# A change to a kernel

A Trainium2 kernel in raw Bass. Each change is traced through the code before it is run; then its result is given, and at the end why.

## The inputs

The reference program's inputs, by name, type and shape:

~~~text
x: float32 [32, 128, 128]
ctx_2048: float32 [32, 128, 256]
L0_attn_attn_mask: int32 [2, 256]
L0_attn_W_q: float32 [16, 128, 64]
L0_attn_W_k: float32 [16, 128, 64]
L0_attn_W_v: float32 [16, 128, 64]
L0_attn_W_o: float32 [16, 64, 128]
L0_attn_b_q: float32 [16, 64]
L0_attn_b_k: float32 [16, 64]
L0_attn_b_v: float32 [16, 64]
L0_attn_b_o: float32 [128]
L0_attn_ln_w: float32 [128]
L0_attn_ln_b: float32 [128]
L0_xattn_w_qkv: float32 [384, 128]
L0_xattn_w_proj: float32 [128, 128]
L0_xattn_b_proj: float32 [128]
L0_ffn_gate_w: float32 [8, 128]
L0_ffn_gate_proj_w: float32 [8, 256, 128]
L0_ffn_up_proj_w: float32 [8, 256, 128]
L0_ffn_down_proj_w: float32 [8, 128, 256]
~~~

## The kernel

This version passes the check below. Parts that the changes do not touch are left out, as marked.

~~~python
from contextlib import ExitStack
import concourse.bass as bass
from concourse import mybir
F32 = mybir.dt.float32
BF16 = mybir.dt.bfloat16
F16 = mybir.dt.float16
I32 = mybir.dt.int32
ALU = mybir.AluOpType
ACT = mybir.ActivationFunctionType
AX_X = mybir.AxisListType.X
P = 128
NB = 32
# ... lines 13 to 20 left out
UNITS = 4
ROWS = 32
SHIFT = 16.0
X2_SCALE = 16.0
W2_SCALE = 16.0
QKV_SCALE = X2_SCALE * W2_SCALE
KEYS2 = 2 * P
NE = 8
# ... lines 29 to 47 left out
NORM_SCALE = 256.0
W_SCALE = 256.0
H_SCALE = 16.0
Z_SCALE = 4.0
# ... lines 52 to 67 left out
def run_batches(eng, first, last, body, steps, after={}):
# ... lines 69 to 85 left out
def build(nc, x, ctx, W_q, W_k, W_v, W_o, b_q, b_k, b_v, b_o, ln_w, ln_b, w_qkv, w_proj, b_proj,
          gate_w, gate_proj_w, up_proj_w, down_proj_w, out):
    es = ExitStack()
    with es:
        def sb(name, shape, dt=F32):
            return es.enter_context(nc.sbuf_tensor(name, shape, dt))
# ... lines 92 to 100 left out
        ident = sb("ident", [P, P])
# ... lines 102 to 157 left out
        xT_hi = sb("xT_hi", [P, P], F16)
        xT_lo = sb("xT_lo", [P, P], F16)
        wqR_hi = sb("wqR_hi", [P, 4, 4, 4, E2], F16)
        wqR_lo = sb("wqR_lo", [P, 4, 4, 4, E2], F16)
        wkR_hi = sb("wkR_hi", [P, 4, 4, 4, E2], F16)
        wkR_lo = sb("wkR_lo", [P, 4, 4, 4, E2], F16)
        w2_hi = sb("w2_hi", [P, 3, P], F16)
        w2_lo = sb("w2_lo", [P, 3, P], F16)
        k_bias = sb("k_bias", [P, 1])
        keys4 = sb("keys4", [P, H, 4, E2], F16)
        q_sub = sb("q_sub", [P, 4, P], F16)
        k_sub = sb("k_sub", [P, 4, P], F16)
        q_part = sb("q_part", [P, 2, 4, P], F16)
        q_shifted = sb("q_shifted", [P, 2, 4, P], F16)
        kT2 = sb("kT2", [P, 3, 4, KEYS2], F16)
        va = sb("va", [P, 3, 2, H, ROWS])
        nmax2 = sb("nmax2", [P, 2, 4, 4])
        padded = sb("padded", [P, 4, 4, ROWS], F16)
        zn = sb("zn", [P, H, E2])
# ... lines 177 to 184 stand in the diff
        gates = sb("gates", [P, 6, NE])
        rt_e = sb("rt_e", [P, 6, NE])
        rt_a = sb("rt_a", [P, 6])
        rt_b = sb("rt_b", [P, 6])
        pair_sum = sb("pair_sum", [P, 6])
        pair_inv = sb("pair_inv", [P, 6])
        total = sb("total", [P, NB])
        topw = sb("topw", [P, NB, TOPK])
        chosen_b = sb("chosen_b", [P, NB, TOPK, NE], BF16)
# ... lines 194 to 196 left out
        slot = sb("slot", [P, NB, TOPK], I32)
        xg = sb("xg", [P, 2, 2, CAPACITY], F16)
# ... lines 199 to 202 left out
        hidden = va[:, :, :, :, :].rearrange("p a k h r -> p (a k h r)").bitcast(F16).rearrange(
# ... lines 204 to 211 left out
        ps = [es.enter_context(nc.psum_tensor(f"ps{i}", [P, 512], F32)) for i in range(8)]
# ... lines 213 to 241 left out
        sa_residual = sem("sa_residual")
        ca_stats = sem("ca_stats"); ca_mean_var = sem("ca_mean_var"); ca_var_eps = sem("ca_var_eps")
        ca_rstd = sem("ca_rstd")
        ca_bias_added = sem("ca_bias_added"); ca_norm = sem("ca_norm")
        ca_context_values = sem("ca_context_values")
        ca_xT_in_bank = sem("ca_xT_in_bank"); ca_xT_high = sem("ca_xT_high"); ca_xT_taken = sem("ca_xT_taken"); high_weights_ready = sem("high_weights_ready")
        ca_context_keys = sem("ca_context_keys"); ca_context_high = sem("ca_context_high")
        ca_keys_in_bank = sem("ca_keys_in_bank"); ca_keys_taken = sem("ca_keys_taken")
        ca_q_in_bank = sem("ca_q_in_bank"); ca_q_subgh = sem("ca_q_subgh"); ca_q_packed = sem("ca_q_packed")
        ca_k_in_bank = sem("ca_k_in_bank"); ca_k_subgh = sem("ca_k_subgh"); ca_k_packed = sem("ca_k_packed")
        ca_v_in_bank = sem("ca_v_in_bank"); ca_v_taken = sem("ca_v_taken")
# ... lines 253 to 257 left out
        ca_inverse_sums = sem("ca_inverse_sums"); ca_normalised = sem("ca_normalised")
        ca_zT_in_bank = sem("ca_zT_in_bank"); ca_zT_taken = sem("ca_zT_taken")
        ca_output = sem("ca_output"); ca_residual = sem("ca_residual")
        ff_stats = sem("ff_stats"); ff_mean_var = sem("ff_mean_var"); ff_var_eps = sem("ff_var_eps")
        ff_rstd = sem("ff_rstd")
        ff_norm = sem("ff_norm"); ff_xT_in_bank = sem("ff_xT_in_bank"); ff_xT_taken = sem("ff_xT_taken")
        ff_x_high = sem("ff_x_high"); ff_x_split = sem("ff_x_split")
        logits_in_bank = sem("logits_in_bank"); logits_taken = sem("logits_taken")
        logits_shifted = sem("logits_shifted"); gates_exp = sem("gates_exp"); routing_step = sem("routing_step")
        chosen_ready = sem("chosen_ready"); ranks_in_bank = sem("ranks_in_bank"); ranks_taken = sem("ranks_taken")
# ... lines 268 to 281 left out
        def _(sp):
# ... lines 283 to 291 left out
            sp.dma_start(raw_s[0:NE, 4, :], gate_w).then_inc(raw_s_loaded, 16)
            sp.dma_start(x_all[:, 4:NB, :], xr[:, 4:NB, :]).then_inc(x_rest_loaded, 16)
# ... lines 294 to 296 left out
            for k in range(TOPK):
                sp.dma_start(y_part[k].rearrange("(p j) d -> p j d", p=P),
                             blank[:, 0:D].bitcast(F32).unsqueeze(1).to_broadcast([P, NB, D])).then_inc(y_zeroed, 16)
# ... lines 300 to 309 left out
            sp.wait_ge(sa_z_in_bank, HALVES * NB)
# ... lines 311 to 326 left out
            sp.wait_ge(rows_scattered, 16 * NB * TOPK)
# ... lines 328 to 341 left out
        def _(pool):
            nc.gpsimd.memset(ident[:, :], 0.0).then_inc(const_filled, 1)
# ... lines 344 to 356 left out
            nc.gpsimd.iota(rev_i[:, :], pattern=[[-1, NE]], base=NE, channel_multiplier=0).then_inc(const_ready, 1)
# ... lines 358 to 363 left out
            nc.gpsimd.tensor_copy(ident_b[:, :], ident[:, :]).then_inc(const_ready, 1)
            nc.gpsimd.tensor_copy(ident_h[:, :], ident[:, :]).then_inc(const_ready, 1)
            def self_attention(b, parity, valid, steps):
                for g in steps:
                    if g == 3 and valid(2):
# ... lines 369 to 375 left out
                        nc.gpsimd.tensor_tensor(xT_lo[:, :], xT[:, :], xT_hi[:, :], ALU.subtract).then_inc(sa_x_low, 1)
                    off, u, _ = back(b, parity, g, 1, G1)
                    if valid(off):
# ... lines 379 to 381 left out
                        nc.gpsimd.tensor_tensor(pr, pr, bcast(rinv[:, u, :], P), ALU.mult).then_inc(sa_probs, 1)
                    if valid(2):
                        n = b + 2
                        if g == 0:
                            pool.wait_ge(sa_mean_var, n + 1)
                            pool.sem_inc(alone)
                            nc.gpsimd.tensor_scalar(ve[:, 0:1], mv[:, 0, 1:2], 1.0 + EPS, EPS ** 2,
                                                    ALU.mult, ALU.add).then_inc(sa_var_eps, 1)
# ... lines 390 to 397 left out
            def cross_attention(b, parity, valid, steps):
                for g in steps:
                    if g == 0 and valid(1):
                        n = b + 1
                        pool.wait_ge(context_loaded, 16 * n + 16)
                        if valid(-2):
                            pool.wait_ge(ca_values_applied, UNITS * (b - 2) + UNITS)
# ... lines 405 to 408 left out
                    if g == 1 and valid(-3):
# ... lines 410 to 412 left out
                        nc.gpsimd.tensor_scalar(ve[:, 3:4], mv[:, 3, 1:2], EPS, NORM_SCALE ** -2,
                                                ALU.add, ALU.mult).then_inc(ff_var_eps, 1)
                        pool.wait_ge(ff_var_eps, n + 1)
                        nc.gpsimd.tensor_tensor(rstd[:, 3:4], ve[:, 3:4], neg_half[:, :], ALU.pow).then_inc(ff_rstd, 1)
                        pool.wait_ge(ff_rstd, n + 1)
                        if n > 0:
                            pool.wait_ge(ff_xT_in_bank, n)
# ... lines 420 to 426 stand in the diff
                        nc.gpsimd.tensor_scalar(ve[:, 2:3], mv[:, 2, 1:2], EPS, None, ALU.add).then_inc(ca_var_eps, 1)
                        pool.wait_ge(ca_var_eps, n + 1)
                        nc.gpsimd.tensor_tensor(rstd[:, 2:3], ve[:, 2:3], neg_half[:, :], ALU.pow).then_inc(ca_rstd, 1)
                        pool.wait_ge(ca_rstd, n + 1)
                        if valid(1):
                            pool.wait_ge(ca_xT_in_bank, n)
                        nc.gpsimd.tensor_scalar(xn2[:, :], x_all[:, n, :], mv[:, 2, 0:1], rstd[:, 2:3],
                                                ALU.subtract, ALU.mult).then_inc(ca_norm, 1)
                    if g == 3 and valid(-3):
                        m = b - 3
                        pool.wait_ge(ff_norm, m + 1)
                        pool.sem_inc(alone)
                        nc.gpsimd.tensor_copy(rows_hi[:, m, :], xn3[:, :]).then_inc(ff_x_high, 1)
                        pool.wait_ge(ff_x_high, m + 1)
                        nc.gpsimd.tensor_tensor(rows_lo[:, m, :], xn3[:, :], rows_hi[:, m, :],
                                                ALU.subtract).then_inc(ff_x_split, 1)
                    if g == 3 and valid(2):
                        n = b + 2
                        pool.wait_ge(context_loaded, 16 * n + 16)
                        if valid(1):
                            pool.wait_ge(ca_keys_in_bank, n)
# ... lines 448 to 452 left out
                        nc.gpsimd.tensor_tensor(keys4[:, :, 1, :], keys, keys4[:, :, 0, :],
                                                ALU.subtract).then_inc(ca_context_keys, 1)
                    if g == 3 and valid(2):
                        n = b + 2
                        pool.wait_ge(ca_norm, n + 1)
# ... lines 458 to 466 left out
            def prepare():
# ... lines 468 to 472 left out
                nc.gpsimd.iota(row_ids, pattern=[[P, NB]], base=0, channel_multiplier=1).then_inc(blank_ready, 1)
# ... lines 474 to 495 left out
        def _(act):
# ... lines 497 to 502 left out
            for i, w in enumerate((wq, wk, wv)):
                act.wait_ge(qkv_loaded[i], 16)
                nc.scalar.activation(w1_hi[:, i, :, :], w[:, :, :], ACT.Copy, scale=W_SCALE).then_inc(w1_high_ready, 1)
            act.wait_ge(wo_loaded, 32)
            nc.scalar.activation(wo_hi[:, :, :], wo[:, :, :], ACT.Copy, scale=W_SCALE).then_inc(wo_high_ready, 1)
            def self_attention(b, parity, valid, steps):
                def copy_transposed(g):
                    off, u, _ = back(b, parity, g, 2, G1)
                    if valid(off):
                        act.wait_ge(sa_pT_in_bank, G1 * (b + off) + u + 1)
                        nc.scalar.copy(probsT[:, u, :], ps[6][:, :]).then_inc(sa_pT_taken, 1)
# ... lines 514 to 521 left out
                for g in steps:
# ... lines 523 to 529 left out
                    if g == 2 and valid(-1):
# ... lines 531 to 533 left out
                        for half in range(HALVES):
                            act.wait_ge(sa_z_in_bank, HALVES * n + half + 1)
                            nc.scalar.activation(zT_hi[:, 4 * half:4 * half + 4, :], ps[half][:, :], ACT.Copy,
                                                 scale=Z_SCALE).then_inc(sa_z_high, 1)
# ... lines 538 to 542 left out
                    if g == 3 and valid(1):
                        n, np_ = b + 1, (parity + 1) % 2
                        for half in range(2):
                            act.wait_ge(sa_projected, 6 * n + 5 + half)
                            nc.scalar.activation(v1[:, np_, 512 * half:512 * half + 512], ps[4 + half][:, :], ACT.Copy,
                                                 scale=1.0 / (X1_SCALE * W_SCALE)).then_inc(sa_v_taken, 1)
            def cross_attention(b, parity, valid, steps):
                near = 6 if valid(0) else 4
                for g in steps:
                    if g == 0 and valid(1):
                        n = b + 1
                        act.wait_ge(ca_q_in_bank, n + 1)
                        nc.scalar.activation(q_sub[:, :, :], ps[near][:, :], ACT.Identity,
                                             scale=low_q[:, 0:1]).then_inc(ca_q_subgh, 1)
                    if g == 0 and valid(-1):
                        n = b - 1
                        act.wait_ge(ca_shift_in_bank, n + 1)
                        nc.scalar.copy(q_shifted[:, n % 2, :, :], ps[5][:, :]).then_inc(ca_shifted, 1)
                    if g == 1 and valid(1):
                        n = b + 1
# ... lines 563 to 585 stand in the diff
                        if t >= 2:
                            act.wait_ge(ca_values_applied, t - 1)
# ... lines 588 to 593 stand in the diff
                        nc.scalar.copy(z_aug, ps[4][:, :]).then_inc(ca_z_taken, 1)
                    if g == 1:
                        for t, b0, n in routed(b, 1):
                            act.wait_ge(logits_shifted, t + 1)
                            nc.scalar.activation(gates[:, 0:n, :], gates[:, 0:n, :], ACT.Exp).then_inc(gates_exp, 1)
            def take_weights(e, part):
# ... lines 600 to 602 left out
                nc.scalar.activation(w_hi[:, e, tiles, :], bank[:, 0:(tiles.stop - tiles.start) * P], ACT.Copy,
                                     scale=W_SCALE).then_inc(weights_high, 1)
            run_batches(act, -1, NB - 2, self_attention, range(G1))
            run_joined(self_attention, cross_attention)
            run_batches(act, 0, NB + 2, cross_attention, range(UNITS))
            for e in range(3):
                peel(cross_attention, NB + 2 + e, range(UNITS))
# ... lines 610 to 619 left out
            for n in range(UNITS_OF_ROWS):
                l, c, e, k, first, tiles = unit_of(n)
                width = tiles * P
                for i in range(HT):
# ... lines 624 to 626 left out
                    nc.scalar.activation(silu[:, n % 2, i, 0:width], ps[i][:, 0:width], ACT.Silu,
                                         scale=1.0 / (NORM_SCALE * W_SCALE)).then_inc(silu_ready, 1)
# ... lines 629 to 635 left out
                nc.scalar.copy(h_hi[:, n % 4, :, 0:width], hT[:, n % 2, :, 0:width]).then_inc(hidden_high, 1)
        @block.vector
        def _(dve):
            dve.wait_ge(ln_transposed, 1)
            nc.vector.tensor_scalar(lnwb[:, :], ps[1][:, 0:2], X1_SCALE, None, ALU.mult).then_inc(ln_ready, 1)
            dve.wait_ge(ln_ready, 1)
            def self_attention(b, parity, valid, steps):
# ... lines 643 to 655 left out
                for g in steps:
                    if g == 3 and valid(2):
# ... lines 658 to 660 left out
                        nc.vector.tensor_scalar(xT[:, :], ps[7][:, 0:P], lnwb[:, 0:1], lnwb[:, 1:2],
                                                ALU.mult, ALU.add).then_inc(sa_xT_taken, 1)
# ... lines 663 to 672 left out
                    if g == 2 and valid(-1):
                        for half in range(HALVES):
                            dve.wait_ge(sa_z_high, HALVES * (b - 1) + half + 1)
                            nc.vector.scalar_tensor_tensor(
                                out=zT_lo[:, 4 * half:4 * half + 4, :], in0=ps[half][:, :].rearrange("p (t q) -> p t q", t=4),
                                scalar=Z_SCALE, in1=zT_hi[:, 4 * half:4 * half + 4, :], op0=ALU.mult,
                                op1=ALU.subtract).then_inc(sa_z_taken, 1)
# ... lines 680 to 695 left out
                    if valid(2):
# ... lines 697 to 705 left out
                        if g == 1:
                            dve.wait_ge(sa_rstd, n + 1)
                            nc.vector.tensor_scalar(xn[:, :], x_all[:, n, :], mv[:, 0, 0:1], rstd[:, 0:1],
                                                    ALU.subtract, ALU.mult).then_inc(sa_norm, 1)
                    if g == 3 and valid(-1):
# ... lines 711 to 713 left out
                        nc.vector.scalar_tensor_tensor(out=x_all[:, n, :], in0=ps[7][:, P:2 * P],
                                                       scalar=1.0 / (Z_SCALE * W_SCALE), in1=x_all[:, n, :],
                                                       op0=ALU.mult, op1=ALU.add).then_inc(sa_residual, 1)
            def prepare():
# ... lines 718 to 722 left out
                for i, w in enumerate((wq, wk, wv)):
                    dve.wait_ge(w1_high_ready, i + 1)
                    nc.vector.scalar_tensor_tensor(out=w1_lo[:, i, :, :], in0=w[:, :, :], scalar=W_SCALE,
                                                   in1=w1_hi[:, i, :, :], op0=ALU.mult,
                                                   op1=ALU.subtract).then_inc(w1_low_ready, 1)
            def prepare_cross():
# ... lines 729 to 734 left out
                for i, f in enumerate((E2 ** -0.5, 1.0, 1.0)):
                    nc.vector.tensor_scalar(w2_hi[:, i, :], wqkvT[:, i, :], f * W2_SCALE, None,
                                            ALU.mult).then_inc(high_weights_ready, 1)
                dve.wait_ge(high_weights_ready, 3)
                for i, f in enumerate((E2 ** -0.5, 1.0, 1.0)):
                    nc.vector.scalar_tensor_tensor(out=w2_lo[:, i, :], in0=wqkvT[:, i, :], scalar=f * W2_SCALE,
                                                   in1=w2_hi[:, i, :], op0=ALU.mult,
                                                   op1=ALU.subtract).then_inc(high_weights_ready, 1)
# ... lines 743 to 750 left out
                nc.vector.scalar_tensor_tensor(out=wo_lo[:, :, :], in0=wo[:, :, :], scalar=W_SCALE, in1=wo_hi[:, :, :],
                                               op0=ALU.mult, op1=ALU.subtract).then_inc(wo_low_ready, 1)
                dve.wait_ge(bv_wo_summed, 1)
                dve.wait_ge(row_biases_loaded, 32)
                nc.vector.tensor_scalar(gateT[:, :], ps[6][:, P:P + NE], 1.0 / NORM_SCALE, None,
                                        ALU.mult).then_inc(raw_s_taken, 1)
# ... lines 757 to 762 left out
                nc.vector.tensor_scalar(k_bias[:, :], jmask[:, 3:4], SHIFT, None, ALU.mult).then_inc(masks_ready, 1)
                dve.wait_ge(masks_ready, 2)
                dve.wait_ge(values_zeroed, 2)
            def pack(dst, part, bank):
                return nc.vector.scalar_tensor_tensor(out=dst, in0=bank, scalar=1.0 / QKV_SCALE, in1=part,
                                                      op0=ALU.mult, op1=ALU.add)
# ... lines 769 to 773 left out
            def shift(t, b0, n):
                own = slice(b0, b0 + n)
                then(nc.vector.reduce_max(rt_a[:, 0:n], logits[:, own, :], AX_X))
                nc.vector.tensor_tensor(gates[:, 0:n, :], logits[:, own, :], bcast(rt_a[:, 0:n], NE),
                                        ALU.subtract).then_inc(logits_shifted, 1)
# ... lines 779 to 806 left out
            def place(t, b0, n):
# ... lines 808 to 818 left out
                then(nc.vector.scalar_tensor_tensor(out=ov, in0=ov, scalar=float(NOWHERE), in1=rk, op0=ALU.mult, op1=ALU.add))
                then(nc.vector.tensor_tensor(ov, ov, chosen_b[:, own, :, :].rearrange("p b k e -> p b (k e)"), ALU.mult))
                then(nc.vector.reduce_sum(slot_f[:, 0:n, :], ov.rearrange("p b (k e) -> p b k e", k=TOPK), AX_X))
                nc.vector.tensor_copy(slot[:, own, :], slot_f[:, 0:n, :]).then_inc(slots_ready, 1)
            def cross_attention(b, parity, valid, steps):
                near = 6 if valid(0) else 4
                for g in steps:
                    if g == 2 and valid(-2):
# ... lines 827 to 829 left out
                        nc.vector.reciprocal(rinv2[:, :], zq[:, :, E2]).then_inc(ca_inverse_sums, 1)
                        dve.wait_ge(ca_inverse_sums, n + 1)
                        nc.vector.tensor_tensor(zn[:, :, :], zq[:, :, 0:E2], bcast(rinv2[:, :], E2),
                                                ALU.mult).then_inc(ca_normalised, 1)
# ... lines 834 to 855 stand in the diff
                        for a in range(2):
                            last = nc.vector.reduce_max(nmax2[:, b % 2, t:t + 2, l + a],
                                                        ps[a][:, :].rearrange("p (t k) -> p t k", t=2), AX_X, negate=True)
                        last.then_inc(ca_max, 1)
                    if g == 0 and valid(1):
# ... lines 861 to 864 left out
                        pack(q_part[:, n % 2, :, :], q_sub[:, :, :],
                             ps[near][:, :].rearrange("p (t q) -> p t q", t=4)).then_inc(ca_q_packed, 1)
                    if g == 0 and valid(-3):
# ... lines 868 to 870 left out
                        nc.vector.tensor_tensor(x_all[:, n, :], ps[7][:, P:2 * P], x_all[:, n, :],
                                                ALU.add).then_inc(ca_residual, 1)
                        dve.wait_ge(ca_residual, n + 1)
# ... lines 874 to 878 left out
                    if g == 0 and valid(2):
                        n = b + 2
                        dve.sem_inc(alone)
                        nc.vector.bn_stats(bst[:, 2, :], x_all[:, n, :]).then_inc(ca_stats, 1)
# ... lines 883 to 893 stand in the diff
                            dve.wait_ge(ca_shift_in_bank, b)
                        nc.vector.tensor_scalar(padded[:, :, :, 24], nmax2[:, b % 2, :, :], 1.0 / SHIFT, None,
                                                ALU.mult).then_inc(ca_max_high, 1)
                        dve.wait_ge(ca_max_high, b + 1)
# ... lines 898 to 903 stand in the diff
                        if g == 3:
                            place(t, b0, n)
                    for t, b0, n in routed(b, 1):
                        if g == 0:
# ... lines 908 to 911 left out
            run_batches(dve, -2, NB - 2, self_attention, range(G1), {-2: prepare, -1: prepare_cross})
            dve.wait_ge(sa_residual, NB - 3)
            run_joined(self_attention, cross_attention)
            dve.wait_ge(sa_residual, NB)
            run_batches(dve, 0, NB + 5, cross_attention, range(UNITS))
            def split_weights(e, part):
# ... lines 918 to 920 left out
                nc.vector.scalar_tensor_tensor(out=w_lo[:, e, tiles, :],
                                               in0=bank[:, 0:(tiles.stop - tiles.start) * P].rearrange("p (c q) -> p c q", q=P),
                                               scalar=W_SCALE, in1=w_hi[:, e, tiles, :], op0=ALU.mult,
                                               op1=ALU.subtract).then_inc(weights_split, 1)
# ... lines 925 to 929 left out
            def weigh_output(n):
# ... lines 931 to 935 left out
                nc.vector.tensor_tensor(y_sb[:, n % YB, 0:tiles, :],
                                        ps[6 + c][:, 0:tiles * D].rearrange("p (j d) -> p j d", d=D),
                                        bcast(weight, D), ALU.mult).then_inc(y_ready, 1)
# ... lines 939 to 946 left out
            for n in range(UNITS_OF_ROWS):
                l, c, e, k, first, tiles = unit_of(n)
                width = tiles * P
                for i in range(HT):
# ... lines 951 to 953 left out
                    nc.vector.scalar_tensor_tensor(out=hT[:, n % 2, i, 0:width], in0=ps[2 + i][:, 0:width],
                                                   scalar=H_SCALE / (NORM_SCALE * W_SCALE), in1=silu[:, n % 2, i, 0:width],
                                                   op0=ALU.mult, op1=ALU.mult).then_inc(hidden_ready, 1)
# ... lines 957 to 963 left out
                nc.vector.tensor_tensor(h_lo[:, n % 4, :, 0:width], hT[:, n % 2, :, 0:width], h_hi[:, n % 4, :, 0:width],
                                        ALU.subtract).then_inc(hidden_split, 1)
# ... lines 966 to 976 left out
        def _(pe):
            def mm(o, l, r, start=True, stop=True, **kw):
                return nc.tensor.matmul(o, l, r, start=start, stop=stop, **kw)
            def self_attention(b, parity, valid, steps):
                for g in steps:
                    if g == 3 and valid(2):
                        pe.wait_ge(sa_norm, b + 3)
                        if valid(-2):
                            pe.wait_ge(sa_residual, b - 1)
                        nc.tensor.transpose(ps[7][:, 0:P], xn[:, :], ident[:, :]).then_inc(sa_xT_in_bank, 1)
# ... lines 987 to 1004 left out
                    if g == 2 and valid(-1):
                        n, before = b - 1, (parity + 1) % 2
                        for half in range(HALVES):
# ... lines 1008 to 1012 left out
                            for i in range(HPG):
                                for a in range(2):
                                    h = 2 * (HPG * half + i) + a
                                    last = mm(ps[half][64 * a:64 * a + 64, i * P:(i + 1) * P],
# ... lines 1017 to 1019 left out
                    off, u, par = back(b, parity, g, 2, G1)
                    if valid(off):
# ... lines 1022 to 1025 left out
                        for i in range(HPG):
                            last = nc.tensor.transpose(ps[6][:, i * P:(i + 1) * P],
                                                       probs[:, u, i * P:(i + 1) * P], ident[:, :])
                        last.then_inc(sa_pT_in_bank, 1)
                    if g == 3 and valid(-1):
                        n = b - 1
                        pe.wait_ge(sa_z_taken, HALVES * n + HALVES)
                        if n == 0:
# ... lines 1034 to 1041 stand in the diff
                                          i == PAIRS - 1 and k == 2)
                        last.then_inc(sa_output, 1)
                    if valid(1) and g < 3:
                        n = b + 1
                        if not valid(0):
# ... lines 1047 to 1049 left out
                        for half in range(2):
# ... lines 1051 to 1055 left out
                            if g < 2:
                                for i in range(4):
                                    pair = 4 * half + i
                                    for k, (w, xs) in enumerate(parts):
# ... lines 1060 to 1075 left out
            def prepare_cross():
# ... lines 1077 to 1080 left out
                nc.tensor.transpose(ps[6][:, P:P + NE], raw_s[0:NE, 4, :], ident[0:NE, 0:NE]).then_inc(raw_s_transposed, 1)
# ... lines 1082 to 1086 left out
            def apply_values(n, u):
                pe.wait_ge(ca_exp, UNITS * n + u + 1)
                if u == 0:
                    pe.wait_ge(ca_context_values, n + 1)
                    pe.wait_ge(ca_v_taken, n + 1)
                    if n > 0:
                        pe.wait_ge(ca_z_taken, n)
                buf = 2 * ((UNITS * n + u) % 2)
                for t in (2 * (u // 2), 2 * (u // 2) + 1):
                    for k in range(2):
                        for a in range(2):
                            l = 2 * (u % 2) + a
                            last = mm(ps[4][ROWS * l:ROWS * l + ROWS, t * P:(t + 1) * P], va[:, n % 3, k, 4 * t + l, :],
                                      probsT[:, buf + a, (2 * (t % 2) + k) * P:(2 * (t % 2) + k + 1) * P],
                                      k == 0, k == 1)
                last.then_inc(ca_values_applied, 1)
            def transposed_scores(n, g):
                t = UNITS * n + g
                if g == 0:
                    pe.wait_ge(ca_shifted, n + 1)
                if t > 0:
                    pe.wait_ge(ca_exp, t)
                for t4 in (2 * (g // 2), 2 * (g // 2) + 1):
                    for k in range(2):
                        for a in range(2):
                            l = 2 * (g % 2) + a
                            r = slice(ROWS * l, ROWS * l + ROWS)
                            at = (2 * (t4 % 2) + k) * P
                            last = mm(ps[2 + a][:, at:at + P], kT2[r, n % 3, t4, k * P:(k + 1) * P],
                                      q_shifted[r, n % 2, t4, :])
                last.then_inc(ca_scores_T, 1)
            def scores(b, g):
                if g == 0:
                    pe.wait_ge(ca_keys_taken, b + 1)
                    pe.wait_ge(ca_k_packed, b + 1)
                    pe.wait_ge(ca_q_packed, b + 1)
                if g > 0 or b > 0:
                    pe.wait_ge(ca_max, UNITS * b + g)
                for i, (t, l) in enumerate(unit_heads(g)):
                    r = slice(ROWS * l, ROWS * l + ROWS)
                    last = mm(ps[i % 2][:, (i // 2) * KEYS2:(i // 2 + 1) * KEYS2], q_part[r, b % 2, t, :],
                              kT2[r, b % 3, t, :])
                last.then_inc(ca_scores, 1)
# ... lines 1130 to 1143 left out
            def transpose_weights(e, part):
# ... lines 1145 to 1147 left out
                if part == 0:
                    for i in range(HT):
                        nc.tensor.transpose(bank[:, i * P:(i + 1) * P], raw_gu[:, HT * e + i, :], ident[:, :])
                        last = nc.tensor.transpose(bank[:, (HT + i) * P:(HT + i + 1) * P], raw_gu[:, HT * (NE + e) + i, :],
                                                   ident[:, :])
                else:
                    for i in range(HT):
                        last = nc.tensor.transpose(bank[:, i * P:(i + 1) * P], raw_d[:, HT * e + i, :], ident[:, :])
                last.then_inc(weights_transposed, 1)
            def cross_attention(b, parity, valid, steps):
                n = b + 1
                near = 6 if valid(0) else 4
                for g in steps:
                    if g == 0 and valid(1):
                        pe.wait_ge(ca_xT_taken, n + 1)
                        if valid(0):
                            pe.wait_ge(ca_v_taken, b + 1)
                        else:
                            pe.wait_ge(sa_v_taken, 2 * NB)
# ... lines 1167 to 1173 stand in the diff
                        if valid(0):
                            pe.wait_ge(ca_keys_taken, b + 1)
                        for t in range(4):
                            mm(ps[5][:, t * P:(t + 1) * P], padded[:, t, :, :].rearrange("p l c -> p (l c)"),
                               ident_h[:, :], True, False)
                            last = mm(ps[5][:, t * P:(t + 1) * P], ident_h[:, :], q_part[:, (b - 1) % 2, t, :],
                                      False, True)
                        last.then_inc(ca_shift_in_bank, 1)
                    if g == 0 and valid(-3):
                        pe.wait_ge(ca_zT_taken, b - 2)
                        if valid(-4):
                            pe.wait_ge(logits_taken, b - 3)
                        for t, b0, r in routed(b - 1, 2):
                            pe.wait_ge(ranks_taken, t + 1)
                        if valid(1):
                            pe.wait_ge(ca_xT_taken, n + 1)
                        mm(ps[7][:, P:2 * P], zT2[:, :], wprojT[:, :]).then_inc(ca_output, 1)
                    if g == 1 and valid(1):
                        if valid(-1):
                            pe.wait_ge(ca_shifted, b)
                        elif valid(0):
                            pe.wait_ge(ca_keys_taken, b + 1)
                        else:
                            pe.wait_ge(sa_v_taken, 2 * NB)
# ... lines 1198 to 1204 stand in the diff
                        if valid(1):
                            pe.wait_ge(ca_q_packed, n + 1)
# ... lines 1207 to 1257 stand in the diff
            run_batches(pe, -2, NB - 2, self_attention, range(G1), {-2: prepare, -1: prepare_cross})
            run_joined(self_attention, cross_attention)
            pe.wait_ge(sa_residual, NB)
            pe.wait_ge(sa_z_taken, HALVES * NB)
            run_batches(pe, 0, NB + 2, cross_attention, range(UNITS))
            pe.wait_ge(raw_experts_loaded, 48)
            pe.wait_ge(ca_exp, UNITS * NB)
            pe.wait_ge(ca_z_taken, NB)
            for e in range(3):
                transpose_weights(e, 0)
                transpose_weights(e, 1)
                peel(cross_attention, NB + 2 + e, range(UNITS))
            transpose_weights(3, 0)
            transpose_weights(3, 1)
            def transpose_rows(l, c):
                first, tiles = CHUNKS[c]
                bank = ps[4][:, 0:tiles * P].bitcast(F16)
# ... lines 1275 to 1341 left out
~~~

## The check

Each version is built for the chip and then run in the instruction-level simulator with its race detector on. The run must end, and the outputs must be finite and agree with the reference within bounds. A version can fail by a data race, a semaphore race, a deadlock, NaN or inf, wrong values, a read of memory that it has not written, or a refusal by the build. The simulator fills memory that was never written with NaN and refuses most reads of bytes that still belong to an earlier tile.

## Change 1, to the kernel above

~~~diff
--- before.py
+++ after.py
@@ -177,8 +177,8 @@
         zT2 = sb("zT2", [P, P])
         rinv2 = sb("rinv2", [P, H])
         xn2 = sb("xn2", [P, D])
-        xT2_hi = sb("xT2_hi", [P, P], F16)
-        xT2_lo = sb("xT2_lo", [P, P], F16)
+        xT2_hi = sb("xT2_hi", [P, 2, P], F16)
+        xT2_lo = sb("xT2_lo", [P, 2, P], F16)
         xn3 = sb("xn3", [P, D])
         xT3 = sb("xT3", [P, P])
         logits = sb("logits", [P, NB, NE])
@@ -420,7 +420,7 @@
                             pool.wait_ge(ff_x_split, n)
                         nc.gpsimd.tensor_scalar(xn3[:, :], x_all[:, n, :], mv[:, 3, 0:1], rstd[:, 3:4],
                                                 ALU.subtract, ALU.mult).then_inc(ff_norm, 1)
-                    if g == 2 and valid(2):
+                    if g == 1 and valid(2):
                         n = b + 2
                         pool.wait_ge(ca_mean_var, n + 1)
                         pool.sem_inc(alone)
@@ -563,23 +563,16 @@
                         act.wait_ge(ca_k_in_bank, n + 1)
                         nc.scalar.activation(k_sub[:, :, :], ps[5][:, :], ACT.Identity, scale=low_k[:, 0:1],
                                              bias=k_bias[:, 0:1]).then_inc(ca_k_subgh, 1)
-                    if g == 2 and valid(1):
-                        n = b + 1
-                        act.wait_ge(ca_keys_in_bank, n + 1)
-                        nc.scalar.copy(kT2[:, n % 3, :, 0:P], ps[5][:, :].rearrange(
-                            "p (t k) -> p t k", t=4)).then_inc(ca_keys_taken, 1)
                     if g == 3 and valid(1):
                         n = b + 1
                         act.wait_ge(ca_v_in_bank, n + 1)
                         nc.scalar.activation(va[:, n % 3, 1, :, 0:E2], ps[near][:, 0:P].rearrange(
                             "p (h e) -> p h e", e=E2), ACT.Copy, scale=1.0 / QKV_SCALE).then_inc(ca_v_taken, 1)
-                    if g == 3 and valid(2):
-                        act.wait_ge(ca_xT_in_bank, b + 3)
-                        if valid(-3):
-                            act.wait_ge(logits_in_bank, b - 2)
-                        if valid(-2):
-                            act.wait_ge(ca_zT_in_bank, b - 1)
-                        nc.scalar.activation(xT2_hi[:, :], ps[7][:, 0:P], ACT.Copy, scale=X2_SCALE).then_inc(ca_xT_high, 1)
+                    if g == 3 and valid(1):
+                        n = b + 1
+                        act.wait_ge(ca_keys_in_bank, n + 1)
+                        nc.scalar.copy(kT2[:, n % 3, :, 0:P], ps[5][:, :].rearrange(
+                            "p (t k) -> p t k", t=4)).then_inc(ca_keys_taken, 1)
                     if valid(-1):
                         t = UNITS * (b - 1) + g
                         act.wait_ge(ca_scores_T, t + 1)
@@ -588,6 +581,11 @@
                         for a in range(2):
                             last = nc.scalar.activation(probsT[:, 2 * (t % 2) + a, :], ps[2 + a][:, :], ACT.Exp)
                         last.then_inc(ca_exp, 1)
+                    if g == 2 and valid(2):
+                        act.wait_ge(ca_xT_in_bank, b + 3)
+                        if valid(-3):
+                            act.wait_ge(ff_xT_taken, b - 2)
+                        nc.scalar.activation(xT2_hi[:, parity, :], ps[7][:, 0:P], ACT.Copy, scale=X2_SCALE).then_inc(ca_xT_high, 1)
                     if g == 0 and valid(-2):
                         n = b - 2
                         act.wait_ge(ca_values_applied, UNITS * n + UNITS)
@@ -834,22 +832,14 @@
                     if g == 2 and valid(-3):
                         n = b - 3
                         dve.wait_ge(ff_xT_in_bank, n + 1)
+                        if valid(2):
+                            dve.wait_ge(ca_xT_in_bank, b + 3)
                         nc.vector.tensor_copy(xT3[:, :], ps[7][:, 2 * P:3 * P]).then_inc(ff_xT_taken, 1)
-                    if g == 3:
-                        if valid(2):
-                            dve.wait_ge(ca_xT_high, b + 3)
-                        if valid(-3):
-                            dve.wait_ge(logits_in_bank, b - 2)
-                        if valid(-2):
-                            dve.wait_ge(ca_zT_in_bank, b - 1)
-                        if valid(2):
-                            nc.vector.scalar_tensor_tensor(out=xT2_lo[:, :], in0=ps[7][:, 0:P], scalar=X2_SCALE,
-                                                           in1=xT2_hi[:, :], op0=ALU.mult,
-                                                           op1=ALU.subtract).then_inc(ca_xT_taken, 1)
-                        if valid(-2):
-                            nc.vector.tensor_copy(zT2[:, :], ps[7][:, P:2 * P]).then_inc(ca_zT_taken, 1)
-                        if valid(-3):
-                            nc.vector.tensor_copy(logits[:, b - 3, :], ps[7][:, 3 * P:3 * P + NE]).then_inc(logits_taken, 1)
+                    if g == 1 and valid(1):
+                        n = b + 1
+                        dve.wait_ge(ca_k_subgh, n + 1)
+                        pack(kT2[:, n % 3, :, P:KEYS2], k_sub[:, :, :],
+                             ps[5][:, :].rearrange("p (t q) -> p t q", t=4)).then_inc(ca_k_packed, 1)
                     if valid(0):
                         dve.wait_ge(ca_scores, UNITS * b + g + 1)
                         (t, l), *_ = unit_heads(g)
@@ -883,11 +873,6 @@
                         dve.wait_ge(ca_stats, n + 1)
                         dve.sem_inc(alone)
                         nc.vector.bn_aggr(mv[:, 2, :], bst[:, 2, :]).then_inc(ca_mean_var, 1)
-                    if g == 1 and valid(1):
-                        n = b + 1
-                        dve.wait_ge(ca_k_subgh, n + 1)
-                        pack(kT2[:, n % 3, :, P:KEYS2], k_sub[:, :, :],
-                             ps[5][:, :].rearrange("p (t q) -> p t q", t=4)).then_inc(ca_k_packed, 1)
                     if g == 3 and valid(0):
                         dve.wait_ge(ca_max, UNITS * b + UNITS)
                         if valid(-1):
@@ -898,6 +883,19 @@
                         nc.vector.scalar_tensor_tensor(out=padded[:, :, :, 25], in0=nmax2[:, b % 2, :, :],
                                                        scalar=1.0 / SHIFT, in1=padded[:, :, :, 24], op0=ALU.mult,
                                                        op1=ALU.subtract).then_inc(ca_max_padded, 1)
+                    if g == 2 and valid(2):
+                        dve.wait_ge(ca_xT_high, b + 3)
+                        nc.vector.scalar_tensor_tensor(out=xT2_lo[:, parity, :], in0=ps[7][:, 0:P], scalar=X2_SCALE,
+                                                       in1=xT2_hi[:, parity, :], op0=ALU.mult,
+                                                       op1=ALU.subtract).then_inc(ca_xT_taken, 1)
+                    if g == 3:
+                        if valid(-3):
+                            dve.wait_ge(logits_in_bank, b - 2)
+                        if valid(-2):
+                            dve.wait_ge(ca_zT_in_bank, b - 1)
+                            nc.vector.tensor_copy(zT2[:, :], ps[7][:, P:2 * P]).then_inc(ca_zT_taken, 1)
+                        if valid(-3):
+                            nc.vector.tensor_copy(logits[:, b - 3, :], ps[7][:, 3 * P:3 * P + NE]).then_inc(logits_taken, 1)
                     for t, b0, n in routed(b, 2):
                         if g == 1:
                             weigh(t, b0, n)
@@ -1034,8 +1032,8 @@
                             pe.wait_ge(wo_low_ready, 1)
                         if valid(2):
                             pe.wait_ge(sa_xT_taken, b + 3)
-                        if not valid(1):
-                            pe.wait_ge(ca_xT_taken, 1 if valid(0) else 2)
+                        if not valid(2):
+                            pe.wait_ge(ca_xT_taken, 1 if valid(1) else 2)
                         for i in range(PAIRS):
                             for k, (z, w) in enumerate(((zT_hi, wo_hi), (zT_hi, wo_lo), (zT_lo, wo_hi))):
                                 last = mm(ps[7][:, P:2 * P], z[:, i, :], w[:, i, :], i == 0 and k == 0,
@@ -1167,7 +1165,7 @@
                         for t in range(4):
                             for k, (w, xs) in enumerate(((wqR_hi, xT2_hi), (wqR_hi, xT2_lo), (wqR_lo, xT2_hi))):
                                 last = mm(ps[near][:, t * P:(t + 1) * P], w[:, t, :, :, :].rearrange("p l a e -> p (l a e)"),
-                                          xs[:, :], k == 0, k == 2)
+                                          xs[:, n % 2, :], k == 0, k == 2)
                         last.then_inc(ca_q_in_bank, 1)
                     if g == 0 and valid(-1):
                         pe.wait_ge(ca_max_padded, b)
@@ -1198,7 +1196,7 @@
                         for t in range(4):
                             for k, (w, xs) in enumerate(((wkR_hi, xT2_hi), (wkR_hi, xT2_lo), (wkR_lo, xT2_hi))):
                                 last = mm(ps[5][:, t * P:(t + 1) * P], w[:, t, :, :, :].rearrange("p l a e -> p (l a e)"),
-                                          xs[:, :], k == 0, k == 2)
+                                          xs[:, n % 2, :], k == 0, k == 2)
                         last.then_inc(ca_k_in_bank, 1)
                     if g == 2 and valid(-2):
                         pe.wait_ge(ca_z_taken, b - 1)
@@ -1207,51 +1205,51 @@
                         for t in range(4):
                             last = nc.tensor.transpose(ps[6][:, t * P:(t + 1) * P], z_aug[:, t * P:(t + 1) * P], ident[:, :])
                         last.then_inc(ca_zq_in_bank, 1)
-                    if g == 2 and valid(1):
+                    if g == 2 and valid(-3):
+                        pe.wait_ge(ff_norm, b - 2)
+                        pe.wait_ge(ca_residual, b - 2)
+                        nc.tensor.transpose(ps[7][:, 2 * P:3 * P], xn3[:, :], ident[:, :]).then_inc(ff_xT_in_bank, 1)
+                    if g == 2 and valid(2):
+                        pe.wait_ge(ca_norm, b + 3)
+                        if not valid(0):
+                            pe.wait_ge(sa_residual, NB + b - 1)
+                        nc.tensor.transpose(ps[7][:, 0:P], xn2[:, :], ident[:, :]).then_inc(ca_xT_in_bank, 1)
+                    if g == 3 and valid(1):
+                        if valid(-2):
+                            pe.wait_ge(ca_normalised, b - 1)
+                        else:
+                            pe.wait_ge(ca_q_packed, n + 1)
+                        for k, (xs, w) in enumerate(((xT2_hi, w2_hi), (xT2_hi, w2_lo), (xT2_lo, w2_hi))):
+                            last = mm(ps[near][:, 0:P], xs[:, n % 2, :], w[:, 2, :], k == 0, k == 2)
+                        last.then_inc(ca_v_in_bank, 1)
+                    if g == 3 and valid(1):
                         pe.wait_ge(ca_context_keys, n + 1)
                         pe.wait_ge(ca_k_packed, n + 1)
                         for t in range(4):
                             last = mm(ps[5][:, t * P:(t + 1) * P],
                                       keys4[:, 4 * t:4 * t + 4, :, :].rearrange("p l a e -> p (l a e)"), ident_h[:, :])
                         last.then_inc(ca_keys_in_bank, 1)
-                    if g == 2 and valid(-3):
-                        pe.wait_ge(ff_norm, b - 2)
-                        pe.wait_ge(ca_residual, b - 2)
-                        nc.tensor.transpose(ps[7][:, 2 * P:3 * P], xn3[:, :], ident[:, :]).then_inc(ff_xT_in_bank, 1)
-                    if g == 3 and valid(1):
-                        if valid(-2):
-                            pe.wait_ge(ca_normalised, b - 1)
-                        else:
-                            pe.wait_ge(ca_q_packed, n + 1)
-                        for k, (xs, w) in enumerate(((xT2_hi, w2_hi), (xT2_hi, w2_lo), (xT2_lo, w2_hi))):
-                            last = mm(ps[near][:, 0:P], xs[:, :], w[:, 2, :], k == 0, k == 2)
-                        last.then_inc(ca_v_in_bank, 1)
+                    if valid(0):
+                        scores(b, g)
+                    if g == 0 and valid(-2):
+                        apply_values(b - 2, UNITS - 1)
+                    if valid(-1):
+                        transposed_scores(b - 1, g)
                     if g == 3:
                         if valid(-3):
                             pe.wait_ge(ff_xT_taken, b - 2)
                         for t, b0, r in routed(b, 2):
                             rank_rows(t, b0, r)
                         if valid(2):
-                            pe.wait_ge(ca_norm, b + 3)
-                            if not valid(0):
-                                pe.wait_ge(sa_residual, NB + b)
-                            if valid(1):
-                                pe.wait_ge(ca_xT_taken, n + 1)
-                            nc.tensor.transpose(ps[7][:, 0:P], xn2[:, :], ident[:, :]).then_inc(ca_xT_in_bank, 1)
+                            pe.wait_ge(ca_xT_taken, b + 3)
                         if valid(-3):
                             mm(ps[7][:, 3 * P:3 * P + NE], xT3[:, :], gateT[:, :]).then_inc(logits_in_bank, 1)
                         if valid(-2):
                             pe.wait_ge(ca_normalised, b - 1)
                             nc.tensor.transpose(ps[7][:, P:2 * P], zn[:, :, :].rearrange("p h e -> p (h e)"),
                                                 ident[:, :]).then_inc(ca_zT_in_bank, 1)
-                    if valid(0):
-                        scores(b, g)
-                    if g == 0 and valid(-2):
-                        apply_values(b - 2, UNITS - 1)
-                    if valid(-1):
-                        transposed_scores(b - 1, g)
-                        if g > 0:
-                            apply_values(b - 1, g - 1)
+                    if valid(-1) and g > 0:
+                        apply_values(b - 1, g - 1)
             pe.wait_ge(const_ready, 9)
             pe.wait_ge(ln_loaded, 32)
             nc.tensor.transpose(ps[1][:, 0:2], raw_ln[:, :], ident[0:2, 0:2]).then_inc(ln_transposed, 1)
~~~

### Trace

1. The diff, hunk by hunk.
- `xT2_hi`, `xT2_lo` become `[P, 2, P]` F16, 256 bytes more each per partition.
- Pool: the `ca_var_eps` / `ca_rstd` / `ca_norm` block moves from g 2 to g 1.
- ACT: the `ca_keys_taken` copy (ps[5]) goes from g 2 to g 3, after V. The `xT2_hi` read of ps[7][:, 0:P] goes from g 3 to g 2, after the exps; it drops its `logits_in_bank` and `ca_zT_in_bank` waits, gains `ff_xT_taken`, and writes slot `parity`.
- DVE: the `xT3` copy gains a wait on `ca_xT_in_bank`. K packing moves ahead of the score maxima. `xT2_lo` moves to g 2, after them. `zT2` and `logits` copies move later in g 3.
- PE self-attention: the `ca_xT_taken` wait starts one batch earlier.
- PE cross-attention: Q, K and V read slot `n % 2`. The xT2 transpose into ps[7] moves to g 2, waiting `sa_residual, NB + b - 1`. Keys move to g 3. The ps[7] group of g 3 moves behind `scores` and `transposed_scores`, with a new `pe.wait_ge(ca_xT_taken, b + 3)`.

2. Is the slot index consistent? The writer at batch b stores n = b + 2 under `parity`, and readers use `n % 2` with n = b + 1 in the following batch. At b = 4 the writer fills slot 0 with batch 6; at b = 5 the readers take n = 6, slot 0. This holds with `parity` = b % 2, which self-attention's `(parity + 1) % 2` for n = b ± 1 also fits. The slot's previous content, batch 4, was last read by V at b = 3, g 3. ACT passed `ca_v_in_bank` there, and PE's later `ca_xT_in_bank` follows that read in matmul program order. `xT2_lo` follows through `ca_xT_high`. The slots are sound.

3. Can Pool's earlier norm stall? At g 1 it needs `ca_mean_var, n + 1`, which DVE gives in its g 0 block, and `ca_xT_in_bank, n`, the previous batch's transpose. That transpose now stands at g 2 of batch b - 1, earlier on PE. The wait also protects `xn2` from being overwritten, so the block closes.

4. ps[5] next. PE at g 3 waits `ca_k_packed, n + 1` before the keys matmul, so the packing read is over. ACT copies at g 3 after `ca_keys_in_bank`. At the next g 0 the shift matmuls wait `ca_keys_taken, b + 1`, and `scores(b, 0)` waits the same. No open access remains in ps[5].

5. The handoff. `not valid(2)` covers self-attention b = 30, 31, 32, with waits 1, 2, 2. Cross b = -2 gives count 1 at g 2 and b = -1 gives 2. The new `sa_residual` waits are 29 for b = -2 and 30 for b = -1. With self b = 30 stepped beside cross b = -2 g by g, the residual before g 3 of self 30 is count 29 and the transpose at g 2 precedes it. That fits. The body of `run_joined` is left out, so the pairing cannot be confirmed; nothing printed contradicts it, and the `steps` argument allows it.

6. ps[7] at g 2 in a middle trip, b = 10. PE waits `ff_norm, 8` and `ca_residual, 8` and writes columns 2P:3P, then waits `ca_norm, 13` and writes 0:P. Could anyone still read the bank? DVE's residual read is over by `ca_residual`, and DVE's earlier reads (zT2, logits, the previous `xT2_lo`) precede it in its FIFO. ACT's previous `xT2_hi` read was finished before the previous `ca_xT_taken`. DVE's `xT3` read now waits `ca_xT_in_bank, 13`, so it cannot meet the transpose. ACT reads after `ff_xT_taken, 8`, and DVE reads `xT2_lo` after `ca_xT_high, 13`. The three reads are strictly chained.

7. Is there a circular wait there? DVE at g 2 needs PE's two transposes, which stand before `scores(b, 2)`. ACT's g 2 exp needs `ca_scores_T`, which PE gives in g 2. `xT2_hi` then follows, and `xT2_lo` after it. PE's new g 3 wait for `ca_xT_taken` comes after `scores(b, 3)`, which needs only `ca_max` 4b + 3 from g 2. The order is acyclic.

8. PE at g 3, where the ps[7] group begins:
`pe.wait_ge(ff_xT_taken, b - 2)`
`for t, b0, r in routed(b, 2): rank_rows(t, b0, r)`
`if valid(2): pe.wait_ge(ca_xT_taken, b + 3)`.
Does `rank_rows` write ps[7]? Its body is left out. The printed use tells: before `mm(ps[7][:, P:2 * P], zT2...)` at g 0, PE waits `ranks_taken` for `routed(b - 1, 2)`, together with `ca_zT_taken` and `logits_taken`, which are ps[7] readers. The `ff_xT_taken` wait, a ps[7] read, also stands directly before `rank_rows`. Both waits make sense for ranks held in bank 7.

9. What orders `rank_rows` against the g 2 reads of ps[7][:, 0:P], at a b with valid(2) and a nonempty `routed(b, 2)`?
- `ff_xT_taken, b - 2` is exactly what releases ACT's `xT2_hi` read, so it comes before both reads.
- `scores(b, 3)` waits `ca_max` 4b + 3, incremented by DVE's g 2 maxima, which stand before `xT2_lo` in DVE's FIFO.
- `transposed_scores(b - 1, 3)` waits `ca_exp` at 4(b - 1) + 3, incremented by the g 2 exps, which stand before `xT2_hi` on ACT.
- V waits `ca_normalised, b - 1`, earlier in DVE's g 2. Keys wait `ca_k_packed`, from g 1.
- A `chosen_ready` wait inside `rank_rows` would not help on the visible schedule: `routed(b, 2)` has `weigh` at g 1 on DVE, and choosing belongs there or earlier.
None of these covers `ca_xT_high, b + 3` or `ca_xT_taken, b + 3`. The only wait that does stands one statement after `rank_rows`.

10. Did the earlier order protect it? There ps[7][:, 0:P] was transposed after `rank_rows`, so its readers came later on every schedule. The move to g 2 put those reads ahead of `rank_rows`. The Trainium skill's PSUM page states that a TensorE write and a ScalarE or VectorE read in one bank and quadrant collide even at disjoint columns. All 128 partitions are involved, so different columns do not save it.

11. Remaining places. Logits and zT come after `ca_xT_taken`, and DVE waits `logits_in_bank` and `ca_zT_in_bank` before its two copies, so those are ordered. For b ≥ 30 there is no xT read and `rank_rows` is safe. `apply_values(b - 1, g - 1)` stays behind the group and keeps its own waits. Shapes and dtypes of the new slices match the old ones.

12. Weighing: no deadlock or misindexed slot was found. The fault is `rank_rows` writing bank 7 while ACT's `xT2_hi` or DVE's `xT2_lo` read of the same bank is unordered with it, in the first routed group with valid(2). It rests on ranks living in ps[7], inferred from the printed waits, and on `routed(b, 2)` being nonempty for some b below 30. The forecast is a data race on a PSUM bank.

Verdict before the run: it fails with a data race (chance of passing: 14 in 100).

### Result

The version failed with a data race.

~~~text
PsumBankConflict: PSUM bank conflict (core 0): PE WRITE(ps7) and the earlier Activation READ(ps7) both use PSUM bank 7, partitions 0-31, and nothing orders them: the earlier instruction is Activation instruction #936 and engine PE is only synchronized with Activation instructions through #935.
Prior Instruction I-4380 : ACT Activation wait:S[ff_xT_taken]>=8 out=[dt.float16@xT2_hi_set:[[256, 128], [1, 128]]] in=[dt.float32@ps7_set:[[512, 128], [1, 128]], 0, 16, 0] func=ActivationFunctionType.Copy  update:S[ca_xT_high]++1
Current Instruction I-16236 :  PE Matmult wait:S[chosen_ready]>=1 out=[dt.float32@ps7_set+392:[[512, 128], [1, 16]]] in=[dt.bfloat16@chosen_b_set:[[512, 128], [1, 16]], dt.bfloat16@upto_set:[[128, 128], [1, 128]]] start_tensor_calc=True stop_tensor_calc=True tile_size=(128, 128) tile_position=(0, 0) 
~~~

## Trying a fix

Step 9 found this. The prior read is ACT's `xT2_hi` copy at b = 10 (`ff_xT_taken` 8); the PE write, after `chosen_ready` 1, is `rank_rows` at column 392 = 3P + NE of ps[7]. The existing `ca_xT_taken` wait must precede the loop, covering both reads.

~~~diff
--- before.py
+++ after.py
@@ -1239,8 +1239,8 @@
                         if valid(-3):
                             pe.wait_ge(ff_xT_taken, b - 2)
+                        if valid(2):
+                            pe.wait_ge(ca_xT_taken, b + 3)
                         for t, b0, r in routed(b, 2):
                             rank_rows(t, b0, r)
-                        if valid(2):
-                            pe.wait_ge(ca_xT_taken, b + 3)
                         if valid(-3):
                             mm(ps[7][:, 3 * P:3 * P + NE], xT3[:, :], gateT[:, :]).then_inc(logits_in_bank, 1)
~~~

`ca_xT_taken` at b + 3 follows DVE's read, which waited `ca_xT_high`, so ACT's read is covered too. Both belong to g 2 and need nothing from PE's g 3 group, so the earlier wait closes no cycle and changes no count. At b of 30 or more no such read exists. The remaining risk is a second fault after batch 10, in left-out routing lines or the drain; the traced orders there look sound. Chance of passing: 88 in 100.

The patched version passed the check.

The run confirms that the order closes the race and that no second fault follows in the simulator; the patched version was not run on a chip. The patch cures the fault. It gives up only the freedom of the rank matmuls to start before DVE's `xT2_lo` read has ended, an overlap that bank 7 forbids anyway, and it keeps the whole change.

## Why change 1 failed

The deciding rule is the Trainium skill's PSUM page: a TensorE write and a ScalarE or VectorE read in one bank and quadrant collide even at disjoint columns. Before the change, the transpose that fills columns 0:P came after the rank matmuls in PE's order, so its readers came later too. A chip would be harmed when the write and the read overlap in time, with PSUM_COLLISION and wrong data (not run).

The trace in hindsight. The forecast before the run was right. Step 9 decided it: the counts it lists all stop short of the read, and the needed wait stands "one statement after `rank_rows`".

Steps 8 and 9 rested on left-out bodies: that ranks live in ps[7], that `routed(b, 2)` is nonempty below 30, and that a `chosen_ready` wait would not help. The message bears all three out. Step 5's pairing in `run_joined` was unseen; the patched version's pass supports it in the simulator. The DVE `xT2_lo` half of step 9 is not in the message; the moved wait in the patched version covers it too.

To carry over. When a PSUM read is moved earlier past another engine's write to the same bank and quadrant, check that the write waits on that read's own semaphore, or on one raised only after it, as `ca_xT_taken` is here. Waits on earlier instructions of the reading engine, and disjoint columns, do not order it.
